# A change to a kernel

A Trainium2 kernel in Tile for eight cores. Each change is traced through the code before it is run; then its result is given, and at the end why.

## The inputs

From the reference program:

~~~python
kernel_name = 'mk_adj_preln_d4_adj_r2_058dcc'
~~~

The reference program's inputs, by name, type and shape, before any split over the cores:

~~~text
x: bfloat16 [8192, 64]
adj: bfloat16 [8192, 8192]
L0_gnn_W: bfloat16 [2, 128, 64]
L1_gnn_weight: bfloat16 [64, 64]
L1_gnn_bias: bfloat16 [64]
L2_gnn_u: bfloat16 [8192, 64]
L3_gnn_W: bfloat16 [64, 128]
~~~

## The kernel

This version passes the check below.

~~~python
import concourse.bass as bass
from concourse import mybir
from concourse.masks import make_identity
BF = mybir.dt.bfloat16
F32 = mybir.dt.float32
I32 = mybir.dt.int32
A = mybir.AluOpType
AF = mybir.ActivationFunctionType
AX = mybir.AxisListType
PE = mybir.EngineType.PE
NCH = 4
R = 8
NACC = 4
NBUF = 7
EPS = 1e-5
def input_shard_spec():
    ax = ("core_a", "core_b", "hbm")
    return {"adj": (ax, None), "x": (ax, None), "L2_gnn_u": (ax, None)}
def kernel(tc, ins, outs):
    nc = tc.nc
    adj, xin, out = ins["adj"], ins["x"], outs[0]
    w0, w1, b1, u, w3 = ins["L0_gnn_W"], ins["L1_gnn_weight"], ins["L1_gnn_bias"], ins["L2_gnn_u"], ins["L3_gnn_W"]
    adj_d = adj.rearrange("(t i b) (r q c) -> b t q i r c", t=4, b=8, r=R, q=4)
    x_v = xin.rearrange("(p c a) d -> p c a d", c=NCH, a=2)
    u_v = u.rearrange("(p c a) d -> p c a d", c=NCH, a=2)
    out_v = out.rearrange("(r m p b) d -> m p r (b d)", r=R, m=2, p=64, b=8)
    with (
        tc.sbuf_pool(name="const", bufs=1) as cp,
        tc.sbuf_pool(name="nat", bufs=NBUF) as natp,
        tc.sbuf_pool(name="work", bufs=3) as wp,
        tc.psum_pool(name="accp", bufs=1) as accp,
        tc.psum_pool(name="tp", bufs=1) as tpp,
        tc.psum_pool(name="csp", bufs=1) as csp,
        tc.psum_pool(name="smp", bufs=2) as smp,
    ):
        AT = cp.tile([128, 32, 1024, 2], BF, name="AT")
        ATw = AT[:].rearrange("k j n e -> k (j n e)").bitcast(I32).rearrange("k (j n) -> k j n", j=32)
        even = cp.tile([128, R, 8, 64], BF, name="even")
        odd = [cp.tile([128, 2, R, 2, 64], BF, name=f"odd_{k}") for k in range(2)]
        hxp = [
            [even[:, :, 2 * c:2 * c + 2, :] for c in range(NCH)],
            [odd[c // 2][:, c % 2] for c in range(NCH)],
        ]
        hx = [hxp[0], hxp[1], hxp[0], hxp[1], hxp[0]]
        last = [(0, 0, 4), (1, 0, 4), (0, 4, 4), (1, 4, 2), (1, 6, 2)]
        half = [slice(m * 64, m * 64 + 64) for m, _, _ in last]
        blks = [slice(b0, b0 + nb) for _, b0, nb in last]
        yall = {
            (m, b0): odd[b0 // 4][m * 64:m * 64 + 64].rearrange("p k r a d -> p (k r a d)").rearrange("p (r b d) -> p r b d", r=R, b=4)
            for m in range(2) for b0 in (0, 4)
        }
        yout = [yall[m, b0 // 4 * 4][:, :, b0 % 4:b0 % 4 + nb] for m, b0, nb in last]
        shared = [even[:]] + [o[:] for o in odd]
        xb = cp.tile([128, NCH, 2, 64], BF, name="xb")
        nc.sync.dma_start(out=xb[:], in_=x_v)
        neghalf = cp.tile([128, 8], F32, name="neghalf")
        nc.gpsimd.memset(neghalf[:], -0.5)
        ident = cp.tile([128, 128], BF, name="ident")
        make_identity(nc, ident[:])
        warm = cp.tile([128, 1], F32, name="warm")
        nc.scalar.activation(out=warm[:], in_=neghalf[:, 0:1], func=AF.Tanh)
        wpr = {}
        def dup(q, name, src):
            t = cp.tile([128, 64], BF, name=name)
            for k in range(2):
                q.dma_start(out=t[k * 64:(k + 1) * 64, :], in_=src)
            return t
        def sel(q, name, src):
            t = cp.tile([128, 2, 64], BF, name=name)
            nc.gpsimd.memset(t[:], 0.0)
            for k in range(2):
                q.dma_start(out=t[k * 64:(k + 1) * 64, k, :], in_=src)
            return t
        def small_loads():
            w0t = dup(nc.gpsimd, "w0t", w0[0, 0:64, :])
            w0b = sel(nc.gpsimd, "w0b", w0[0, 64:128, :])
            wpr["WT"] = [None, w0t]
            wpr["WB"] = [None, w0b]
        def late_loads():
            w1t = dup(nc.sync, "w1t", w0[1, 0:64, :])
            wpr["WB"].append(sel(nc.sync, "w1b", w0[1, 64:128, :]))
            wpr["WT"] += [w1t, dup(nc.sync, "wl1", w1[:, :])]
            bias_b = cp.tile([128, 64], BF, name="bias_b")
            nc.sync.dma_start(out=bias_b[:], in_=b1[:].partition_broadcast(128))
            w3n = cp.tile([64, 128], BF, name="w3n")
            nc.sync.dma_start(out=w3n[:], in_=w3[:, :])
            ub = cp.tile([128, NCH, 2, 64], BF, name="ub")
            nc.sync.dma_start(out=ub[:], in_=u_v)
            wpr.update(w3=w3n, b=bias_b, u=ub)
        with tc.collective(replica_groups=[list(range(8))], shared_outs=shared, sems=23) as cc, tc.manual_schedule():
            sems = list(cc.sems)
            nat, arr, dma = [], [], [10.15]
            def load(free):
                k = len(nat)
                if k < 32:
                    t = natp.tile([128, 2048], BF, name="natpiece")
                    for g in range(4):
                        nc.sync.dma_start(out=t[g * 32:(g + 1) * 32, :].rearrange("i (r c) -> i r c", r=R), in_=adj_d[k // 4, k % 4, g])
                    nat.append(t)
                    dma[0] = max(dma[0], free + 1.6) + 1.59
                    arr.append(dma[0] + 0.8)
            def layernorm(xt, nb, name, mask=None, xc=None, between=()):
                st = wp.tile([128, nb, 6], F32, name=f"st{nb}", bufs=1 if nb == 8 else 3)
                mv = wp.tile([128, nb, 2], F32, name=f"mv{nb}", bufs=1 if nb == 8 else 3)
                for k in range(nb):
                    nc.vector.bn_stats(st[:, k, :], xt[:, k, :])
                for f in between:
                    f()
                for k in range(nb):
                    nc.vector.bn_aggr(mv[:, k, :], st[:, k, :])
                ve = wp.tile([128, nb], F32, name=f"ve{nb}", bufs=1 if nb == 8 else 3)
                nc.vector.tensor_scalar(out=ve[:], in0=mv[:, :, 1], scalar1=EPS, scalar2=None, op0=A.add)
                rstd = wp.tile([128, nb], F32, name=f"rstd{nb}", bufs=1 if nb == 8 else 3)
                nc.gpsimd.tensor_tensor(out=rstd[:], in0=ve[:], in1=neghalf[:, 0:nb], op=A.pow)
                xc = xc if xc is not None else wp.tile([128, nb, 64], F32, name=f"xc{nb}", bufs=1 if nb == 8 else 3)
                h = cp.tile([128, nb, 64], BF, name="h" + name)
                return h, rstd, xc, mask, xt, mv
            def layernorm_center(ln):
                h, rstd, xc, mask, xt, mv = ln
                nc.vector.tensor_tensor(out=xc[:], in0=xt, in1=mv[:, :, 0:1].to_broadcast([128, h.shape[1], 64]), op=A.subtract)
                return ln
            def layernorm_tail(ln):
                h, rstd, xc, mask, xt, mv = ln
                nb = h.shape[1]
                rb = rstd[:].unsqueeze(2).to_broadcast([128, nb, 64])
                if mask is None:
                    nc.vector.scalar_tensor_tensor(out=h[:], in0=xc[:], scalar=0.0, in1=rb, op0=A.max, op1=A.mult)
                else:
                    xm = wp.tile([128, nb, 64], F32, name=f"xm{nb}", bufs=1 if nb == 8 else 3)
                    nc.vector.scalar_tensor_tensor(out=xm[:], in0=xc[:], scalar=0.0, in1=mask, op0=A.max, op1=A.mult)
                    nc.vector.tensor_tensor(out=h[:], in0=xm[:], in1=rb, op=A.mult)
                return h
            def share(dst, src, sem):
                n = cc.remote_dma_broadcast_einops(dst, src, remote_sem=sem, repeat="R p a f -> S p R a f")
                cc.wait_inc(sem, n, acquire=[dst])
            def transpose_pair(src, name):
                pt = tpp.tile([128, 128], BF, name="pt")
                for g in range(2):
                    nc.tensor.transpose(pt[g * 64:(g + 1) * 64, :], src[:, g, :], ident[:])
                t = cp.tile([128, 128], BF, name=name)
                nc.scalar.copy(t[:], pt[:])
                return t
            for k in range(NBUF):
                load(0.0)
                if k == 3:
                    dma[0] += 3.2
            x0 = cp.tile([128, 8, 64], F32, name="x0")
            nc.vector.tensor_copy(x0[:], xb[:].rearrange("p c a d -> p (c a) d"))
            mask = cp.tile([128, NCH, 2, 64], F32, name="mask")
            h0 = layernorm_tail(layernorm_center(layernorm(x0[:], 8, "0", xc=mask[:].rearrange("p c a d -> p (c a) d"))))
            share(even[:], h0[:], sems[22])
            hT = {}
            small_loads()
            WT, WB = wpr["WT"], wpr["WB"]
            I2 = cp.tile([128, 64], BF, name="I2")
            W3f = cp.tile([128, 2, 64], BF, name="W3f")
            nc.gpsimd.memset(W3f[:], 0.0)
            W3nT = cp.tile([128, 64], BF, name="W3nT")
            def prep():
                nc.gpsimd.tensor_tensor(out=I2[:], in0=ident[:, 0:64], in1=ident[:, 64:128], op=A.add)
                pt = tpp.tile([128, 128], BF, name="pt")
                for k in range(2):
                    for g in range(2):
                        nc.tensor.transpose(pt[g * 64:(g + 1) * 64, k * 64:(k + 1) * 64], wpr["w3"][:, k * 64:(k + 1) * 64], ident[0:64, 0:64])
                nc.scalar.copy(W3nT[:], pt[:, 64:128])
                for g in range(2):
                    nc.scalar.copy(W3f[g * 64:(g + 1) * 64, g, :], pt[g * 64:(g + 1) * 64, 0:64])
                WT.append(I2)
                WT.append(W3nT)
                WB.extend([None, None, W3f])
                nc.gpsimd.tensor_scalar(out=mask[:], in0=wpr["u"][:], scalar1=0.1, scalar2=1.0 / 0.9, op0=A.is_ge, op1=A.mult)
            def dstrip(k):
                n = {29: 2, 31: 4}.get(k, 1)
                src = nat[k][:].bitcast(I32).rearrange("i (r c b) -> i r b c", r=R, b=4)
                for m in range(n):
                    nc.vector.transpose(ATw[:, m * 32 // n:(m + 1) * 32 // n, k * 32:(k + 1) * 32], src[:, m * 8 // n:(m + 1) * 8 // n])
            ones = cp.tile([128, 32], BF, name="ones")
            nc.gpsimd.memset(ones[:], 1.0)
            unit = cp.tile([128, 2], F32, name="unit")
            nc.gpsimd.memset(unit[:, 0:1], 1.0 / 32)
            nc.gpsimd.memset(unit[:, 1:2], 1.0)
            dpart = [cp.tile([128, 128], F32, name=f"dpart{b}") for b in range(8)]
            csacc = {}
            def colsum(b, part):
                if part == 0:
                    csacc[b] = csp.tile([128, 256], F32, name="cs")[:, 0:128]
                s = csacc[b]
                for k in range(part * 4, part * 4 + 4):
                    for g in range(4):
                        nc.tensor.matmul(s[g * 32:(g + 1) * 32, :], lhsT=ones[:], rhs=AT[:, 2 * k + g // 2, b * 128:(b + 1) * 128, g % 2], start=k == 0, stop=k == 15)
                if part == 3:
                    nc.scalar.copy(dpart[b][:], s)
            def stripsum(b, k):
                lo = b * 128 + k * 16
                nc.vector.tensor_reduce(out=dpart[b][:, k * 16:(k + 1) * 16], in_=AT[:, :, lo:lo + 16, :].rearrange("p j n e -> p n j e"), axis=AX.XY, op=A.add)
            def inverse(lo, hi):
                s = smp.tile([128, 4, 64], F32, name="sm")
                for b in range(lo, hi):
                    for m in range(2):
                        nc.tensor.matmul(s[m * 64:(m + 1) * 64, 0, b:b + 1], lhsT=dpart[b][:, m * 64:(m + 1) * 64], rhs=unit[:, b // 6:b // 6 + 1], start=True, stop=True, skip_group_check=True)
                d = wp.tile([128, 8], F32, name="dsum", bufs=2)
                nc.vector.tensor_scalar(out=d[:, lo:hi], in0=s[:, 0, lo:hi], scalar1=1.0, scalar2=None, op0=A.add)
                nc.vector.reciprocal(rdeg[:, lo:hi], d[:, lo:hi])
            acc, bank = {}, {}
            first = [(0, 2), (2, 4), (4, 5), (5, 6), (6, 7), (7, 8)]
            parts = [((0, 128), (128, 256))] * 2 + [((0, 128),)] * 3 + [((0, 64), (64, 128))]
            needs = (0, 0, 1, 1, 2, 3, 4, 5)
            def main(p, i, j):
                if (p, i) not in acc:
                    a = csp.tile([128, 256], F32, name="cs") if (p, i) == (2, 3) else accp.tile([128, 256], F32, name=f"acc{bank[p, i]}")
                    acc[p, i] = (a, [0, 0])
                t, n = acc[p, i]
                part, steps, lo, row, hi = 0, 2 * NCH, 0, i * 256, 256
                if p == 1:
                    part, steps, row = j // R, R, first[i][0] * 128
                    lo, hi = parts[i][part]
                    todo = [(j % R, c, g) for c in range(NCH) for g in range(2)]
                if p == 2 and i == 3:
                    part, lo, hi, j = j // 8, j // 8 * 128, j // 8 * 128 + 128, j % 8
                if p == 1:
                    pass
                elif p == 2 and j >= 4:
                    todo = [(r, j // 2, j % 2) for r in range(R)]
                else:
                    todo = [(r, j // 2, g) for r in range((j % 2) * 4, (j % 2) * 4 + 4) for g in range(2)]
                if p == 5:
                    hi = 64 * last[i][2]
                for k, (r, c, g) in enumerate(todo):
                    o = t[(k % 2) * 64:(k % 2) * 64 + 64, lo:hi]
                    if p < 5:
                        rhs = AT[:, r * 4 + c, row + lo:row + hi, g]
                    else:
                        o = o.rearrange("p (b q) -> p b q", q=64)
                        rhs = AT[:, r * 4 + c, :, g].rearrange("k (b p) -> k b p", p=128)[:, blks[i], half[i]]
                    nc.tensor.matmul(
                        o, lhsT=hx[p - 1][c][:, r, g, :], rhs=rhs,
                        start=(n[part] == 0 and k < 2), stop=(n[part] == steps - 1 and k >= len(todo) - 2),
                        skip_group_check=p == 1 or (p, i) == (2, 3),
                    )
                n[part] += 1
            ys = {}
            def evac(p, i):
                t = acc[p, i][0]
                n = last[i][2] if p == 5 else 2 * (first[i][1] - first[i][0]) if p == 1 else 4
                if n < 4 or p < 5:
                    y = wp.tile([128, 256], BF, name="ys")
                    nc.scalar.copy(y[:, 0:n * 64], t[:, 0:n * 64])
                    ys[p, i] = [y[:, k * 64:(k + 1) * 64] for k in range(n)]
                else:
                    y = [wp.tile([128, 128], BF, name=f"y5{k}") for k in range(2)]
                    nc.scalar.copy(y[0][:], t[:, 0:128])
                    nc.vector.tensor_copy(y[1][:], t[:, 128:256])
                    ys[p, i] = [y[k // 2][:, (k % 2) * 64:(k % 2) * 64 + 64] for k in range(4)]
            def smalls(p, i):
                y = ys[p, i]
                s = smp.tile([128, 4, 64], F32, name="sm")
                two = p <= 2
                for k in range(len(y)):
                    c, blk, m = (first[i][0] // 2, k // 2 + first[i][0] % 2, k % 2) if p == 1 else (i, k // 2, k % 2)
                    o = s[half[i], k, :] if p == 5 else s[m * 64:(m + 1) * 64, blk, :]
                    if two:
                        nc.tensor.matmul(o, lhsT=hT[p, c][:, m * 64:(m + 1) * 64], rhs=WB[p][:, blk, :], start=True, stop=False, skip_group_check=True)
                    nc.tensor.matmul(o, lhsT=y[k], rhs=WT[p][:], start=not two, stop=True, skip_group_check=True)
                return s if p == 5 else s[:, 0:2, :]
            hnext, inc = {}, []
            gate = cp.tile([128, 1], BF, name="gate")
            def post(p, i, s, between=()):
                if p == 1:
                    lo, hi = first[i][0] % 2, (first[i][1] - 1) % 2 + 1
                    c = first[i][0] // 2
                    h = hnext[1, c] if lo else cp.tile([128, 2, 64], BF, name=f"x1_{c}")
                    nc.scalar.activation(out=h[:, lo:hi, :], in_=s[:, lo:hi, :], func=AF.Tanh)
                    if i == 4:
                        nc.gpsimd.tensor_copy(gate[:], nat[31][:, 0:1])
                    share(hx[1][c][:, :, lo:hi, :], h[:, lo:hi, :], sems[i if i < 4 else 16 + i])
                    hnext[1, c] = h
                    return
                elif p < 5:
                    src = s
                    if p == 2:
                        src = wp.tile([128, 2, 64], F32, name="th")[:]
                        nc.scalar.activation(out=src, in_=s, func=AF.Tanh)
                    xn = x0[:, 2 * i:2 * i + 2, :]
                    nc.vector.tensor_tensor(out=xn, in0=src, in1=xn, op=A.add)
                    return layernorm(xn, 2, f"{p}_{i}", mask=mask[:, i] if p == 3 else None, between=between)
                else:
                    y = cp.tile([128, 4, 64], BF, name=f"y{i}")
                    nb = last[i][2]
                    h = y[half[i], 0:nb]
                    if i < 4:
                        f = wp.tile([128, 4, 64], F32, name="yf")
                        nc.vector.tensor_tensor(out=f[half[i], 0:nb], in0=s[half[i], 0:nb], in1=rdeg[half[i], blks[i]].unsqueeze(2).to_broadcast([64, nb, 64]), op=A.mult)
                        nc.vector.tensor_tensor(out=h, in0=f[half[i], 0:nb], in1=x0[half[i], blks[i], :], op=A.add)
                    else:
                        for k in range(nb):
                            b = last[i][1] + k
                            nc.vector.scalar_tensor_tensor(out=y[half[i], k, :], in0=s[half[i], k, :], scalar=rdeg[half[i], b:b + 1], in1=x0[half[i], b, :], op0=A.mult, op1=A.add)
                    inc.append(cc.remote_dma_broadcast_einops(yout[i], h, remote_sem=sems[16 + min(i, 3)], repeat="R p a f -> S p R a f"))
                    if i == 4:
                        cc.wait_inc(sems[19], inc[3] + inc[4], acquire=[yout[3], yout[4]])
                    elif i < 3:
                        cc.wait_inc(sems[16 + i], inc[i], acquire=[yout[i]])
                    if i != 3:
                        b0 = last[i][1] // 4 * 4
                        nc.sync.dma_start(out=out_v[last[i][0]][:, :, b0 * 64:b0 * 64 + 256], in_=yall[last[i][0], b0].rearrange("p r b d -> p r (b d)"))
                    return
                send(p, i, h)
            def post_tail(p, i, ln):
                send(p, i, layernorm_tail(ln))
            def send(p, i, h):
                share(hx[p][i], h[:], sems[(p - 1) * NCH + i])
                hnext[p, i] = h
            def add_bias():
                for i in range(NCH):
                    xn = x0[:, 2 * i:2 * i + 2, :]
                    nc.gpsimd.tensor_tensor(out=xn, in0=xn, in1=wpr["b"][:].unsqueeze(1).to_broadcast([128, 2, 64]), op=A.add)
            def own_T(p, i):
                if p == 1:
                    hT[2, i] = transpose_pair(hnext[1, i], f"hT2_{i}")
                elif p == 4:
                    hT[5, i] = transpose_pair(hnext[4, i], f"hT5_{i}")
            def own_mm(i):
                t = hT[5, i]
                s = csp.tile([128, 256], F32, name="cs")[:, 0:128].rearrange("p (a d) -> p a d", a=2)
                for blk in range(2):
                    for m in range(2):
                        nc.tensor.matmul(s[m * 64:(m + 1) * 64, blk, :], lhsT=t[:, m * 64:(m + 1) * 64], rhs=WB[5][:, blk, :], start=True, stop=True, skip_group_check=True)
                xr = x0[:, 2 * i:2 * i + 2, :]
                nc.vector.tensor_tensor(out=xr, in0=s, in1=xr, op=A.add)
            rdeg = cp.tile([128, 8], F32, name="rdeg")
            LAT = {1: 5.5, 2: 5.0, 3: 5.0, 4: 5.0, 5: 3.0}
            t, dve = 12.0, 16.5
            nd = 0
            bready = {}
            avail = {}
            left = {(p, i): (len(parts[i]) * R if p == 1 else 4 * NCH if (p, i) == (2, 3) else 2 * NCH) for p in range(1, 6) for i in range({1: 6, 5: 5}.get(p, NCH))}
            todo = [(p, i, j) for (p, i), n in left.items() for j in range(n)]
            bfree = [0.0] * NACC
            lns = {}
            csum = [(b, k) for b in range(6) for k in range(4)]
            ssum = [(b, k) for b in (6, 7) for k in range(8)]
            csfree = 0.0
            events = [(22.0, 3, 0, 0), (71.2, 4, 0, 0)]
            while todo or events or nd < 32:
                assert t < 400.0
                while nd < 32 and t >= arr[nd]:
                    dve = max(dve, arr[nd]) + (1.17 if nd < 31 else 1.27)
                    dstrip(nd)
                    load(dve)
                    if len(nat) == 32 and len(wpr["WT"]) == 2:
                        late_loads()
                    bready[nd // 4, nd % 4] = dve + 0.1
                    nd += 1
                if nd == 32 and ssum and ((3, 3) in avail and dve <= t + 1.0 or left[2, 0] > 0 and dve <= t + 0.3) and not any(e[0] < t + 0.4 and e[1] in (0, 2, 7) for e in events):
                    stripsum(*ssum.pop(0))
                    dve = max(dve, t) + 1.1
                    if not ssum:
                        events.append((t + 6.0, 5, 6, 8))
                ev = sorted(e for e in events if e[0] <= t)
                if ev:
                    e = ev[0]
                    events.remove(e)
                    _, kind, p, i = e
                    t += 0.1
                    if kind == 0:
                        due = [e for e in events if e[1] == 7] if 1 < p < 5 else []
                        events = [e for e in events if e not in due]
                        lns[p, i] = post(p, i, smalls(p, i), [lambda w=w: post_tail(w[2], w[3], lns[w[2], w[3]]) for w in due])
                        if 1 < p < 5:
                            dve = max(dve, t + 0.4) + 1.3
                            layernorm_center(lns[p, i])
                            events.append((t + 1.2, 7, p, i))
                        avail[p + 1, i] = t + {1: (6.2, 5.5, 5.5, 5.0, 5.0, 2.0), 2: (4.8, 5.0, 5.7, 6.0)}.get(p, (4.8,) * 6)[i]
                        if p == 1 and i < 4:
                            w = 0.33 * (first[i][1] - first[i][0])
                            dma[0] += w
                            for k in range(nd, len(arr)):
                                arr[k] += w if arr[k] > t + 3.4 else 0.0
                        if p == 4 or p == 1 and i not in (2, 4):
                            events.append((t + LAT[p] - 1.5, 1, p, first[i][0] // 2 if p == 1 else i))
                    elif kind == 1:
                        own_T(p, i)
                        if p == 4:
                            events.append((t + 0.7, 2, p, i))
                    elif kind == 2:
                        own_mm(i)
                    elif kind == 3:
                        for k in range(NCH):
                            hT[1, k] = transpose_pair(h0[:, 2 * k:2 * k + 2, :], f"hT1_{k}")
                    elif kind == 4:
                        prep()
                    elif kind == 5:
                        inverse(p, i)
                        t += 0.05 * (i - p)
                    elif kind == 7:
                        post_tail(p, i, lns[p, i])
                        t -= 0.1
                        if (p, i) == (2, 3):
                            add_bias()
                        dve = max(dve, t + 0.9) + 0.3
                    continue
                def ok(w):
                    p, i, j = w
                    if p == 1:
                        b, q = first[i][0] + (j // R if i < 2 else 0), 1 if i == 5 and j < R else 3
                        if t < 22.5 or bready.get((b, q), 1e9) - (0.5 if b == 7 and j < R and j % R < 4 else 0.8 - 0.3 * (j % R // 2) if j >= R and b == 7 else 0.0) > t:
                            return False
                    elif (p, i) == (2, 3):
                        return (j < 8 or left[2, 3] <= 8) and bready.get((6 + j // 8, 3), 1e9) <= t and not csum and csfree <= t and avail.get((2, needs[j % 8]), 1e9) <= t
                    elif avail.get((p, needs[j] if p == 2 else j // 2), 1e9) > t or p == 2 and (left[1, i] > 0 or i == 2 and left[1, 3] > 0):
                        return False
                    return (p, i) in bank or min(bfree) <= t
                cand = [w for w in todo if ok(w)]
                late = csum and left[3, 3] == 0
                if cand and not (late and csfree <= t):
                    w = p, i, j = min(cand)
                    todo.remove(w)
                    if (p, i) not in bank and (p, i) != (2, 3):
                        bank[p, i] = bfree.index(min(bfree))
                        bfree[bank[p, i]] = 1e9
                    main(p, i, j)
                    t += 0.27 if (p, i) == (2, 3) else 0.525 if 1 < p < 5 or p == 5 and i < 3 else 0.27 if p == 5 else 0.27 if i < 5 else 0.17
                    left[p, i] -= 1
                    if left[p, i] == 0:
                        evac(p, i)
                        if (p, i) != (2, 3):
                            bfree[bank[p, i]] = t + 0.5
                        events.append((t + (0.5 if p <= 2 else 0.7), 0, p, i))
                elif csum and bready.get((csum[0][0], 3), 1e9) <= t and csfree <= t:
                    b, k = csum.pop(0)
                    colsum(b, k)
                    t += 0.27
                    if k == 3:
                        csfree = t + 0.6
                        if b in (2, 5):
                            events.append((t + 0.7, 5, b - 2, b + 1))
                else:
                    t += 0.05
~~~

## The check

Each version is built for the chip and then run in the instruction-level simulator with its race detector on. The run must end, and the outputs must be finite and agree with the reference within bounds. A version can fail by a data race, a semaphore race, a deadlock, NaN or inf, wrong values, a read of memory that it has not written, or a refusal by the build. The simulator fills memory that was never written with NaN and refuses most reads of bytes that still belong to an earlier tile. Tile gives a tile its slot at its first write; tiles of one tag take their slots in the order in which the code first writes them, while other ready work may be reordered; a deadlock over slots is found when the kernel is built.

## Change 1, to the kernel above

~~~diff
--- before.py
+++ after.py
@@ -351,7 +351,7 @@
                         late_loads()
                     bready[nd // 4, nd % 4] = dve + 0.1
                     nd += 1
-                if nd == 32 and ssum and ((3, 3) in avail and dve <= t + 1.0 or left[2, 0] > 0 and dve <= t + 0.3) and not any(e[0] < t + 0.4 and e[1] in (0, 2, 7) for e in events):
+                if nd == 32 and ssum and ((3, 3) in avail and dve <= t + (0.3 if left[4, 3] else 1.0) or left[2, 0] > 1 and dve <= t + 0.3) and not any(e[1] in (0, 2, 7) for e in events) and (left[2, 0] > 0 or left[4, 3] == 0 or 1 not in left.values()):
                     stripsum(*ssum.pop(0))
                     dve = max(dve, t) + 1.1
                     if not ssum:
@@ -433,6 +433,6 @@
                     if k == 3:
                         csfree = t + 0.6
                         if b in (2, 5):
-                            events.append((t + 0.7, 5, b - 2, b + 1))
+                            events.append((t + (0.7 if b == 2 else 14.0), 5, b - 2, b + 1))
                 else:
                     t += 0.05
~~~

### Trace

1. The hunks. Hunk 1 changes the gate on `stripsum(*ssum.pop(0))`. The slack becomes 0.3 until `left[4, 3]` is zero, the early clause asks `left[2, 0] > 1`, any queued event of kind 0, 2 or 7 blocks, and a new clause looks for a 1 in `left`. It moves DVE reads of `AT` and writes of `dpart[6]` and `dpart[7]`. Hunk 2 moves `inverse(3, 6)` from 0.7 to 14.0 after the colsum of b = 5. That touches `dpart[3..5]`, tag `sm` (2 slots), tag `dsum` (2 slots) and `rdeg[:, 3:6]`. No shape or semaphore changes.

2. Hunk 2, order of read and write. The first reader of `rdeg` is `post(5, 0)`, through `rdeg[half[i], blks[i]]` with blks 0:4, so column 3 must be written by then. Could the delay of 14 put the writer after it? `(2, 3)` may run only with `not csum`, so the colsum of b = 5 precedes all 16 of its steps. Those cost 16 × 0.27 = 4.3. Phases 3 and 4 then hold up to 64 steps of 0.525, about 33.6, and phase 4 alone has 16.8. Some phase 3 steps could run early, but `avail[3, 3]` is set only at `post(2, 3)` plus 6.0, and `avail[4, 3]` and `avail[5, 3]` each follow another post plus 4.8. The sum to `post(5, 0)` exceeds 4.3 + 6 + 4.8 + 4.8 = 19.9, beyond 14. Column 3 is written first.

3. Slots of `sm` for the moved call. `inverse` allocates s, writes it by matmul on columns lo..hi, and its `tensor_scalar` reads exactly `s[:, 0, lo:hi]`. Each event of kind 0 emits `smalls` and the reader in `post` together, so no open `sm` tile spans the insertion. The matmuls write one column each with `start=True`; each column is a single complete product, so clearing the bank's bits harms nothing. The PE write and DVE read are dependencies that the framework orders.

4. The operand `unit[:, b // 6]` for b = 3..5 is 1/32, since colsum gives 32 equal rows; b = 6, 7 use 1.0 on strip partials. Neither hunk alters the split.

5. Hunk 1, does `ssum` always empty? The loop runs `while todo or events or nd < 32`, which omits `ssum`. If strips remained, `events.append((t + 6.0, 5, 6, 8))` would not happen and `rdeg[:, 6:8]` would never be written. Sixteen strips of 1.1 need places.

6. Count the windows. Early: `avail[2, 4]` is `post(1, 4)` plus 5, and nd reaches 32 about four strips after b = 6 completes, so perhaps zero to two strips. After `post(2, 3)` its kind 7 event fires 1.2 later and charges DVE about 1.2; `avail[3, 3]` comes 6.0 after the post, leaving about three strips. During phase 3, tiles ending 4.2 apart block for about 1.9 plus the DVE charge, leaving about one strip each for two gaps. Between phases 3 and 4, roughly three strips fit. Phase 4 repeats about two.

7. Could `1 not in left.values()` stall for long? Phase 3 and 4 steps become available in pairs by `j // 2`, so waiting tiles rest at 8, 6, 4 or 2. A 1 lasts about 0.525 until the next step, as `min(cand)` takes the same tile. The clause costs little, and `left[4, 3] == 0` turns it off.

8. After `left[4, 3] == 0` the slack is 1.0. From `post(4, 3)` to `avail[5, 3]` there are 4.8, less the kind 7 wait of 1.2 and kind 2 waits of 0.7, so about three strips; total near 12 to 15 so far. Phase 5 posts queue only kind 0 for 0.7, so between tiles the gate opens for about 3.5, three strips each. `(5, 2)` ends after most of 12.6 of phase 5 work, while `inverse(6, 8)` needs 6.0 past the last strip. The margin is a few units, estimated and not exact.

9. Moved strip reads: `AT` columns of b = 6 and 7 are complete because `nd == 32` is still required, so `dstrip` wrote them. `dpart` slices of 16 columns per k tile 0..127 completely. The DVE order against `layernorm` halves only shifts in time.

10. Weighing. The riskiest access is `rdeg[:, 6:8]` in `post(5, 2)`, whose writer depends on 16 strips finishing about 6 before it; the relaxed gate once `left[4, 3] == 0` makes that likely. Column 3 is closed by `not csum` on `(2, 3)`. No other fault stands, so the forecast is a pass, with a residual chance of unwritten `rdeg`.

Verdict before the run: it passes the check (chance of passing: 76 in 100).

### Result

The version read memory that it had not written, or went out of bounds.

~~~text
concourse.bass_interp.WorkerFailure: Worker process crashed during simulation: 1 (exit code 1), 2 (exit code 1), 3 (exit code 1), 4 (exit code 1), 5 (exit code 1), 6 (exit code 1), 7 (exit code 1), 8 (exit code 1)
Worker 1 raised RuntimeError: Attempt to read data for sbuf tensor rdeg_225 (id: 44) accessed memory that's partially uninitialized
(The other workers' errors are in this exception's `raised`, and on stderr.)
~~~

## Trying a fix

Steps 5 and 10 name this fault: `rdeg_225`, partially uninitialized, is likely `rdeg[:, 6:8]`, read by `post(5, 2)` before `inverse(6, 8)`. Hunk 1's narrower gate spends step 8's estimated margin. The repair must order the writer before that reader in emission, whatever the clock estimates.

~~~diff
--- before.py
+++ after.py
@@ -364,4 +364,12 @@
                     t += 0.1
                     if kind == 0:
+                        if (p, i) == (5, 2):
+                            if ssum:
+                                events.append((t, 5, 6, 8))
+                            while ssum:
+                                stripsum(*ssum.pop(0))
+                            for d in [d for d in events if d[1] == 5]:
+                                events.remove(d)
+                                inverse(d[2], d[3])
                         due = [e for e in events if e[1] == 7] if 1 < p < 5 else []
                         events = [e for e in events if e not in due]
~~~

Before `smalls(5, 2)` is emitted, every remaining strip and pending `inverse` is now emitted, so columns 4 to 7 of `rdeg` have a writer ahead of their first reader. Columns 0 to 3 keep the margin of step 2. No `sm` tile is open at that point, and `inverse` runs once per range. The remaining risk is a second fault hidden by the crash, such as a race in the shifted order; that weighs little. Chance of passing: 88 in 100.

The patched version passed the check.

The run confirms that emitting the remaining strips and the pending `inverse` calls before `smalls(5, 2)` cures the fault; the patched version was not run on a chip. It also places the reader. The patch changes nothing emitted before `smalls(5, 2)`, so an unwritten column 3 at `post(5, 0)` or `post(5, 1)` would still have failed. As `inverse(3, 6)` writes columns 3 to 5 together, the missing columns were 6 and 7, and their first reader is `post(5, 2)`. The run does not show which part of change 1 set the fault off. Both hunks stay. Strips still left then are issued in one run, outside the gate. `post(5, 0)` and `post(5, 1)` still rest on the clock estimate of step 2.

## Why change 1 failed

The rule is from the kernel's own schedule: under `tc.manual_schedule()` the code emits writer and reader in the order of its estimated clock, and no dependency can reach back to a writer emitted after its reader. The clock alone placed `inverse(6, 8)`. Before the change a slack of 1.0 and the test `e[0] < t + 0.4` let the strips go early enough.

A chip would be harmed: the code would multiply by whatever bytes `rdeg` held, giving wrong outputs (not run).

The trace in hindsight. Step 5 found the right question; steps 6 and 8 answered it with a favourable estimate. Step 8 says "three strips each" between phase 5 tiles and "The margin is a few units", yet its own total of 12 to 15 left one to four strips for phase 5. Even if no phase 5 step ran ahead, `(5, 2)` ends 3 × 8 × 0.525 = 12.6 after `avail[5, 3]`, plus 0.7, so the last strip had to go by about 13.3 − 6.0 = 7.3 into the phase. That was not set against the strip count.

Steps 6 and 8 also space the tiles 4.2 apart. While `avail[p, 3]` is pending, `min(cand)` runs the next tile ahead, so the first two tiles of a phase can end closer together and the window between them shrinks. In phase 5 the same running ahead brings `(5, 2)` nearer. Step 10 then called a pass while naming this very access as the riskiest.

The printed loop, with the 6.0, could have been replayed for t. The patched version needs no such replay for columns 4 to 7: their writer is emitted before `post(5, 2)` at the latest.

To carry over. When a change tightens the gate on deferred work in a hand-emitted schedule, either force the writer out before the first reader in the code, as the patch does, or replay the clock to the last piece plus its fixed delay and compare that with the emission of the first reader.
